# A change to a kernel

A Trainium2 kernel in raw Bass. Each change is traced through the code before it is run; then its result is given, and at the end why.

## The inputs

From the reference program:

~~~python
kernel_name = 'mk_gnn_preln_d2_gnn_r8_53ac95'
~~~

The reference program's inputs, by name, type and shape:

~~~text
x: float32 [6250, 256]
src: int32 [206250]
dst: int32 [206250]
edge_attr_64: float32 [206250, 64]
L0_gnn_W1: float32 [320, 512]
L0_gnn_b1: float32 [512]
L0_gnn_W2: float32 [512, 256]
L0_gnn_b2: float32 [256]
L1_gnn_w_neigh: float32 [256, 256]
L1_gnn_w_self: float32 [256, 256]
L1_gnn_b_self: float32 [256]
~~~

## The kernel

This version passes the check below. Parts that the changes do not touch are left out, as marked.

~~~python
from contextlib import ExitStack
import numpy as np
import concourse.bass as bass
from concourse import mybir
from concourse.alu_op_type import AluOpType as ALU
ACT = mybir.ActivationFunctionType
AX = mybir.AxisListType
F32 = mybir.dt.float32
F16 = mybir.dt.float16
BF16 = mybir.dt.bfloat16
I32 = mybir.dt.int32
U32 = mybir.dt.uint32
P = 128
def gnn_kernel(nc, x, src, dst, edges, w1, b1, w2, b2, wneighT, wselfT, bself, out):
    N, D = x.shape
    E, FE = edges.shape
    HID = w1.shape[1]
    DH = D // P
    HB = HID // P
    CH = 8
    GE = CH * P
    G = -(-E // GE)
    GF = G - 1
    REPEATED = GF * GE - (E - GE)
    G0 = min(G, P)
    G1 = G - G0
    T = 2 * (-(-N // (2 * P)))
    NP = T * P
    TF = N // P
    REST = N - TF * P
    TN = TF + 1
    U = T // 2
    WIN = 48
    NW = -(-N // WIN)
    SLOTS = 6
    PARTS = 3
    FULL = G // SLOTS
    TAIL = G - FULL * SLOTS
    LAG = PARTS - 1
    H0 = 7, 7 + U
    XL = 8
    XPARTS = TF // XL
    SPAN = 3
    BODIES = (FULL - H0[0]) // SPAN
    REMAIN = G - (H0[0] + BODIES * SPAN) * SLOTS
    BESIDE = BODIES
    NEED = -(-4 * P // (SPAN * SLOTS))
    LIMIT = NEED, 4 * P - NEED * SLOTS * H0[0]
    NM = 2 * P
    SL = P
    CB = NP // 2 // P
    CT = P // 2
    KEYS = 2 * TN
    SC = 8
    ST = CT // SC
    BC = SC // 2
    KB = 5
    KEY0 = U // 2 - 3
    NOKEY = 1024.0
    SCALE = 2048.0
    EPS = 1e-5
    assert 0 < TAIL < SLOTS and G1 < P and FULL > H0[1] and U % SPAN == 1 and U % 2 == 1
    assert TF % XL == 0 and XPARTS < H0[0] and FE == 64 and NP >= N + WIN and 2 * P >= NEED * LAG
    assert TN % 4 == 1 and T == TN + 1 and CB % KB == 0 and CB == U and BC * KEYS <= 512
    assert KEY0 == BESIDE + 1 and CB // KB == 5 and E < 2 ** 24
    ctx = ExitStack()
    with ctx:
        def sb(name, shape, dt):
            return ctx.enter_context(nc.sbuf_tensor(name, shape, dt))
        def sem(name):
            return ctx.enter_context(nc.semaphore(name))
        def sems(name, n=2):
            return [sem(f"{name}{q}") for q in range(n)]
        table = nc.dram_tensor("h1_table", (NP, 2 * D), F16).ap()
        xr = sb("xr", [P, T, D], F32)
        hreg = sb("hreg", [P, T, D], F32)
        h0T = hreg[:, :, :].rearrange("p t (h n) -> p t h n", h=DH)
        htab = hreg[:, :, :].rearrange("p t d -> p (t d)").bitcast(F16).rearrange("p (t d) -> p t d", t=T)
        sumT = hreg[:, :, :].rearrange("p t d -> p (t d)").rearrange("p (h n) -> p h n", h=DH)
        areg = sb("areg", [P, NP], F32)
        acc = areg
        adj = areg[:, :].bitcast(BF16)[:, 0:2 * P * TN].rearrange("p (q n h) -> p q n h", q=2, n=P)
        rs1 = sb("rs1", [P, T], F32)
        nm1 = sb("nm1", [P, T], F32)
        cntN = sb("cntN", [P, T], F32)
        invT = sb("invT", [P, T], F32)
        relT = sb("relT", [P, G, CH], F32)
        base = sb("base", [1, G], I32)
        flag = sb("flag", [1, 2], I32)
        kreg = sb("kreg", [P, 2, CB, SL], I32)
        pairs16 = kreg[:, :, :, :].rearrange("p k b s -> p (k b s)").bitcast(F16).rearrange(
            "p (k j d) -> p k j d", k=2, d=2)
        w1a = sb("w1a", [FE, HID], F32)
        w1b = sb("w1b", [P, DH, HID], F32)
        w2s = sb("w2s", [P, HB, D], F32)
        wns = sb("wns", [P, DH, D], F32)
        wss = sb("wss", [P, DH, D], F32)
        b1T = sb("b1T", [P, HB], F32)
        b2bc = sb("b2bc", [P, D], F32)
        bsbc = sb("bsbc", [P, D], F32)
        ident = sb("ident", [P, P], F32)
        ident16 = sb("ident16", [P, P], F16)
        ones = sb("ones", [P, P], F32)
        iota = sb("iota", [P, WIN], F32)
        iota16 = sb("iota16", [P, P], F16)
        below = sb("below", [P, 2, P], F32)
        tiles_before = sb("tiles_before", [T, CB], F32)
        node0 = sb("node0", [P, CB], F32)
        oreg = sb("oreg", [P, 2, KB * SL], F32)
        more = sb("more", [P, 2, KB * SL], F16)
        hbuf = sb("hbuf", [P, 2, 2, D], F32)
        hids = sb("hids", [P, 2, HB, NM], F32)
        deg = sb("deg", [FE, NM], F32)
        h0buf = sb("h0buf", [P, 2, D], F32)
        aggn = sb("aggn", [FE, 2, NM], F32)
        st6 = sb("st6", [P, 2, 2, 6], F32)
        mv = sb("mv", [P, 2, 2, 2], F32)
        ve = sb("ve", [P, 2, 2], F32)
        sd = sb("sd", [P, 2, 2], F32)
        rsq = sb("rsq", [P, 2, 2], F32)
        nmq = sb("nmq", [P, 2, 2], F32)
        epst = sb("epst", [P, 1], F32)
        ln0 = sb("ln0", [P, 6, T], F32)
        viol = sb("viol", [P, 11], F32)
        limit = sb("limit", [P, 2], F32)
        noplace = sb("noplace", [P, CB // KB], F32)
        wstart = sb("wstart", [P, 1], F32)
        relw = sb("relw", [P, CH], F32)
        tot = sb("tot", [T, 1], F32)
        totb = sb("totb", [T, CB], F32)
        startu = sb("startu", [P, CB], U32)
        key, away = oreg[:, 0, :], oreg[:, 1, :]
        wspace = relT[:, :, :].rearrange("p g c -> p (g c)")
        khi = wspace[:, 0:KB * SL].bitcast(I32)
        key16 = [wspace[:, KB * SL:2 * KB * SL].bitcast(F16)[:, 0:KB * SL], more[:, 0, :]]
        lo16 = [wspace[:, KB * SL:2 * KB * SL].bitcast(F16)[:, KB * SL:2 * KB * SL], more[:, 1, :]]
        h16 = hids[:, :, :, :].rearrange("p a b n -> p (a b n)").bitcast(BF16)
        onesrc = h16[:, 0:2 * SC * P].rearrange("p (q c n) -> p q c n", q=2, c=SC)
        onekey = h16[:, 2 * SC * P:2 * SC * (P + KEYS)].rearrange("p (q c k) -> p q c k", q=2, c=SC)
        layer1 = oreg[:, :, :].rearrange("p a b -> p (a b)")
        sumN = layer1[:, 0:D]
        h1buf = layer1[:, D:2 * D]
        bothT = hbuf[:, 1, :, :].rearrange("p k d -> p (k d)")
        finished = [hbuf[:, 0, q, :] for q in range(2)]
        space = kreg[:, :, :, :].rearrange("p k b s -> p (k b s)")
        slot = CH * FE
        words = [space[:, a * slot:b * slot] for a, b in
                 ((0, SLOTS), (SLOTS, SLOTS + PARTS), (SLOTS + PARTS, SLOTS + 2 * PARTS))]
        edg, rest = (v.bitcast(F32).rearrange("p (q c f) -> p q c f", c=CH, f=FE) for v in words[0:2])
        low = words[2].bitcast(BF16).rearrange("p (q c f) -> p q c f", q=PARTS, c=CH)
        edg_top, rest_top = (v.bitcast(BF16).rearrange("p (q c f d) -> p q c f d", c=CH, f=FE, d=2)[:, :, :, :, 1]
                             for v in words[0:2])
        oneh = oreg[:, :, :].rearrange("p a b -> p (a b)").bitcast(BF16)[:, 0:PARTS * CH * WIN].rearrange(
# ... lines 154 to 168 left out
        cpl = [ctx.enter_context(nc.psum_tensor(f"couples{n}", [P, 2, 512], F32)) for n in range(2)]
        bank = [cpl[0][:, 0, :], cpl[0][:, 1, :], cpl[1][:, 0, :], cpl[1][:, 1, :]]
        bank16 = bank[1].bitcast(F16)
        bank += [ctx.enter_context(nc.psum_tensor(f"bank{n}", [P, 512], F32))[:, :] for n in range(4, 8)]
        s_raw = sem("s_raw")
        s_x = sems("s_x_", XPARTS)
        s_w = sem("s_w")
        s_zero = sem("s_zero")
        s_const = sem("s_const")
        s_viol = sem("s_viol")
        s_violT = sem("s_violT")
# ... lines 180 to 262 left out
        def edge_rows(g):
            return edges[bass.ds(g * GE, GE), :].rearrange("(p c) f -> p (c f)", c=CH)
        last_edge_rows = edges[E - GE:E, :].rearrange("(p c) f -> p (c f)", c=CH)
        def in_windows(eng):
            eng.wait_ge(s_flag, 1)
            return eng.value_load(flag[0:1, 0:1], min_val=0, max_val=1) < 1
        def in_places(eng):
            eng.wait_ge(s_flag1, 1)
            return eng.value_load(flag[0:1, 1:2], min_val=0, max_val=1) < 1
        def later(i):
            return not isinstance(i, int) or i > 0
        def group_at(k, j):
            return H0[0] + SPAN * k + j // SLOTS, j % SLOTS
        def loop(eng, body, first, end, step=1):
            with eng.Fori(first, end, step) as i:
                body(i)
        def load_index_table(sp, into, done, v):
            sp.dma_start(into[0:G0, 0, :], v[0:G0 * GE].rearrange("(g j) -> g j", g=G0)).then_inc(done, 16)
            sp.dma_start(into[0:G1 - 1, 1, :], v[G0 * GE:GF * GE].rearrange("(g j) -> g j", g=G1 - 1)).then_inc(done, 16)
            sp.dma_start(into[G1 - 1:G1, 1, :], v[E - GE:E].rearrange("(g j) -> g j", g=1)).then_inc(done, 16)
        def transpose_table(pe, into, tab, c):
            for b, m in ((0, G0), (1, G1)):
                ins = pe.transpose(into[:, b * P:b * P + m],
                                   tab[0:m, b, :].rearrange("g (p c) -> g c p", c=CH)[:, c, :], ident[0:m, 0:m])
            return ins
        def mask_repeated(pool, v):
            return pool.affine_select(out=v, in_=v, compare_op=ALU.is_ge, fill=-NOKEY * 8, base=-REPEATED,
                                      pattern=[[1, CH]] + [[0, 2]] * (len(v.shape) - 2), channel_multiplier=CH)
        def tile_pairs(v, g):
            return v[:, bass.ds(g, 1), :, :].rearrange("p a c d -> p (a c) d")
        def tile_of(v, t):
            return v[:, bass.ds(t, 1), :].rearrange("p a d -> p (a d)")
        block = ctx.enter_context(nc.Block())
        @block.sync
        def _(sp):
            load_index_table(sp, rawi, s_raw, dst)
            with nc.allow_non_contiguous_dma(reason="one index of each group"):
                sp.dma_start(base[0:1, 0:GF], dst[0:GF * GE].rearrange("(g j) -> j g", g=GF)[0:1, :]).then_inc(s_raw, 16)
            sp.dma_start(base[0:1, GF:G], dst[E - GE:E - GE + 1].rearrange("(a b) -> a b", a=1)).then_inc(s_raw, 16)
            def load(i, q, rows_of=None):
                if later(i):
                    sp.wait_ge(s_esum[q], i)
                sp.dma_start(edg[:, q, :, :].rearrange("p c f -> p (c f)"),
                             edge_rows(SLOTS * i + q) if rows_of is None else rows_of).then_inc(s_edges[q], 16)
            for q in range(SLOTS):
                load(0, q)
            def load_x(part):
                t = part * XL
                sp.dma_start(xr[:, t:t + XL, :],
                             x[t * P:(t + XL) * P, :].rearrange("(t p) d -> p t d", p=P)).then_inc(s_x[part], 16)
                if part == XPARTS - 1:
                    sp.dma_start(xr[0:REST, TF, :], x[TF * P:N, :]).then_inc(s_x[part], 16)
            def load_weights():
                sp.dma_start(b2bc[:, :], b2.rearrange("(a n) -> a n", a=1).broadcast_to([P, D])).then_inc(s_w, 16)
                sp.dma_start(bsbc[:, :], bself.rearrange("(a n) -> a n", a=1).broadcast_to([P, D])).then_inc(s_w, 16)
                sp.dma_start(w1a[:, :], w1[0:FE, :]).then_inc(s_w, 16)
                sp.dma_start(w1b[:, :, :], w1[FE:FE + D, :].rearrange("(h p) n -> p h n", p=P)).then_inc(s_w, 16)
                sp.dma_start(w2s[:, :, :], w2.rearrange("(h p) n -> p h n", p=P)).then_inc(s_w, 16)
                sp.dma_start(wns[:, :, :], wneighT.rearrange("(h p) n -> p h n", p=P)).then_inc(s_w, 16)
                sp.dma_start(wss[:, :, :], wselfT.rearrange("(h p) n -> p h n", p=P)).then_inc(s_w, 16)
                with nc.allow_non_contiguous_dma(reason="a bias on the partitions"):
                    sp.dma_start(b1T[:, :], b1.rearrange("(h p) -> p h", p=P)).then_inc(s_w, 16)
            sp.wait_ge(s_zero, 1)
            load_x(0)
            with sp.If(in_windows(sp)):
                def load_slots(i):
                    for q in range(SLOTS):
                        load(i, q)
                for i in range(1, H0[0]):
                    load_slots(i)
                    if i < XPARTS:
                        load_x(i)
                load_weights()
                loop(sp, load_slots, H0[0], FULL)
                for q in range(TAIL - 1):
                    load(FULL, q)
                load(FULL, TAIL - 1, last_edge_rows)
            with sp.Else():
                for part in range(1, XPARTS):
                    load_x(part)
                load_weights()
                def load_any(g, rows_of=None):
                    sp.wait_ge(a_group, g)
                    sp.dma_start(edg[:, 0, :, :].rearrange("p c f -> p (c f)"),
                                 edge_rows(g) if rows_of is None else rows_of).then_inc(a_edges, 16)
                loop(sp, load_any, 1, GF)
                load_any(GF, last_edge_rows)
            with sp.If(in_places(sp)):
                def result(i, q, n=P):
                    sp.wait_ge(s_res, 2 * i + q + 1)
                    sp.dma_start(out[bass.ds((2 * i + q) * P, n), :], finished[q][0:n, :]).then_inc(s_out[q], 16)
                def two(i):
                    result(i, 0)
                    result(i, 1)
                loop(sp, two, 0, TF // 2)
                result(TF // 2, 0, REST)
                sp.wait_ge(s_out[0], 16 * (TF // 2 + 1))
                sp.wait_ge(s_out[1], 16 * (TF // 2))
            with sp.Else():
                sp.wait_ge(s_adj, ST)
                sp.wait_ge(s_tab[0], U // 2 + 1)
                sp.wait_ge(s_tab[1], U // 2)
                sp.dma_start(table.rearrange("(t p) d -> p t d", p=P), htab).then_inc(n_table, 16)
                load_index_table(sp, raw1i[:, 0], n_raw, dst)
                load_index_table(sp, raw1i[:, 1], n_raw, src)
                def any_result(t, n=P):
                    sp.wait_ge(n_res, t + 1)
                    sp.dma_start(out[bass.ds(t * P, n), :], hbuf[0:n, 0, 0, :]).then_inc(n_out, 16)
                loop(sp, any_result, 0, TF)
                any_result(TF, REST)
                sp.wait_ge(n_out, 16 * TN)
        @block.gpsimd
        def _(pool):
            pool.memset(xr[:, TF:T, :], 0.0).then_inc(s_zero, 1)
            pool.memset(viol[:, :], 0.0)
            pool.memset(epst[:, :], EPS)
            pool.memset(ident[:, :], 0.0)
            pool.memset(ones[:, :], 1.0)
            pool.memset(below[:, :, :], 0.0)
            pool.memset(tiles_before[:, :], 0.0)
            pool.iota(iota[:, :], pattern=[[1, WIN]], base=0, channel_multiplier=0,
                      allow_small_or_imprecise_dtypes=True)
            pool.iota(iota16[:, :], pattern=[[1, P]], base=0, channel_multiplier=0,
                      allow_small_or_imprecise_dtypes=True)
            pool.iota(limit[:, :], pattern=[[LIMIT[0] * P, 2]], base=LIMIT[1], channel_multiplier=LIMIT[0],
                      allow_small_or_imprecise_dtypes=True)
            pool.iota(node0[:, :], pattern=[[2 * P, CB]], base=0, channel_multiplier=2,
                      allow_small_or_imprecise_dtypes=True)
            pool.drain()
            pool.affine_select(out=ident[:, :], in_=ident[:, :], compare_op=ALU.not_equal, fill=1.0,
                               base=0, pattern=[[-1, P]], channel_multiplier=1)
            pool.drain()
            pool.tensor_copy(ident16[:, :], ident[:, :])
            for k in range(2):
                pool.affine_select(out=below[:, k, :], in_=below[:, k, :], compare_op=ALU.is_ge, fill=1.0,
                                   base=k * P, pattern=[[-2, P]], channel_multiplier=1)
            pool.affine_select(out=tiles_before[:, :], in_=tiles_before[:, :], compare_op=ALU.is_ge, fill=1.0,
                               base=0, pattern=[[-2, CB]], channel_multiplier=1).then_inc(s_const, 1)
            pool.memset(low[:, :, :, :].rearrange("p q c f -> p (q c f)"), 1.0)
            pool.memset(acc[:, :], 0.0).then_inc(s_const, 1)
            pool.wait_ge(s_idx_act, CH)
            mask_repeated(pool, relP[:, GF, :, :]).then_inc(s_masked, 1)
            def add_b2(u):
                pool.wait_ge(s_h0, 2 * u + 2)
                v = xr[:, bass.ds(2 * u, 2), :]
                pool.tensor_tensor(v, v, b2bc[:, :].unsqueeze(1).broadcast_to([P, 2, D]), ALU.add).then_inc(s_b2, 1)
            def low_of(q):
                return pool.tensor_tensor(low[:, q, :, 0:FE], rest[:, q, :, :], rest_top[:, q, :, :], ALU.subtract)
            with pool.If(in_windows(pool)):
                def low_part(i, q):
                    pool.wait_ge(s_rest[q], i + 1)
                    low_of(q % PARTS).then_inc(s_low[q], 1)
                def low_parts(i):
                    for q in range(SLOTS):
                        low_part(i, q)
                def with_b2(i):
                    low_parts(i)
                    add_b2(i - H0[0])
                loop(pool, low_parts, 0, H0[0])
                pool.wait_ge(s_w, 8 * 16)
                loop(pool, with_b2, H0[0], H0[1])
                loop(pool, low_parts, H0[1], FULL)
                for q in range(TAIL):
                    low_part(FULL, q)
            with pool.Else():
                pool.wait_ge(a_trc, CH)
                mask_repeated(pool, dstT0[:, GF, :]).then_inc(s_masked, 1)
                pool.wait_ge(s_w, 8 * 16)
                loop(pool, add_b2, 0, U)
                def any_low(g):
                    pool.wait_ge(a_rest, g + 1)
                    low_of(0).then_inc(a_low, 1)
                loop(pool, any_low, 0, G)
            pool.wait_ge(s_start, 1)
            for b in range(CB):
                for k, v in enumerate((dst, src)):
                    pool.indirect_dma_start(kreg[:, k, b, :], None, v.rearrange("(e a) -> e a", a=1),
# ... lines 440 to 443 left out
                def add_bs(t):
                    pool.wait_ge(s_h1, t + 1)
                    v = tile_of(xr, t)
                    pool.tensor_tensor(v, v, bsbc[:, :], ALU.add).then_inc(s_bs, 1)
# ... lines 448 to 451 left out
                def any_group(n):
                    pool.wait_ge(n_table, 16)
                    pool.wait_ge(n_stage, n)
                    for c in range(CH):
                        pool.indirect_dma_start(rows[:, c, :], None, table,
                                                bass.IndirectOffsetOnAxis(ap=stage[:, c:c + 1], axis=0)).then_inc(n_rows, 16)
                loop(pool, any_group, 1, G + 1)
        @block.scalar
        def _(act):
# ... lines 461 to 465 left out
            def passes(part):
# ... lines 467 to 475 left out
                for t in range(lo, hi):
                    if t % 8 == 0 and t > lo:
                        act.drain()
                    act.activation(unused[:, t % 8, :], xr[:, t, :], ACT.Square, bias=ln0[:, 1, t:t + 1], scale=1.0,
# ... lines 480 to 485 left out
            def hidden(i, q, own=0):
                if later(i):
                    act.wait_ge(s_outp[q], i)
                for k in range(2):
                    act.wait_ge(s_hidp[q], 2 * i + k + 1)
                    for b in range(2):
                        ins = act.activation(hids[:, q, 2 * k + b, :], bank[4 + k - 2 * q * own][:, b * NM:(b + 1) * NM],
                                             ACT.Relu, bias=b1T[:, 2 * k + b:2 * k + b + 1])
                    ins.then_inc(s_hids[q], 1)
            def sd_of(i, q):
                act.wait_ge(s_var1[q], i + 1)
                act.activation(sd[:, q, :], ve[:, q, :], ACT.Sqrt).then_inc(s_sd1[q], 1)
            def h1(i, q):
                u = 2 * i + q
                act.wait_ge(s_ln1[q], i + 1)
                act.activation(rs1[:, bass.ds(2 * u, 2)], rsq[:, q, :], ACT.Copy)
                act.activation(nm1[:, bass.ds(2 * u, 2)], nmq[:, q, :], ACT.Copy)
                if later(i):
                    act.wait_ge(s_tab[q], i)
                for t in range(2):
                    act.activation(hbuf[:, q, t, :], tile_of(xr, 2 * u + t),
                                   ACT.Relu, bias=nmq[:, q, t:t + 1], scale=rsq[:, q, t:t + 1])
                act.drain()
                act.activation(htab[:, bass.ds(2 * u, 2), 0:D], hbuf[:, q, :, :], ACT.Copy).then_inc(s_hi[q], 1)
            def h0(u):
                if later(u):
                    act.wait_ge(s_h0tr, u)
                else:
                    act.wait_ge(s_ln0, 1)
                for t in range(2):
                    act.activation(h0buf[:, t, :], tile_of(xr, 2 * u + t), ACT.Relu, bias=ln0[:, 5, bass.ds(2 * u + t, 1)],
                                   scale=ln0[:, 4, bass.ds(2 * u + t, 1)]).then_inc(s_h0, 1)
            def copy_h0(u):
                act.wait_ge(s_h0tr, u + 1)
                act.activation(h0T[:, bass.ds(2 * u, 2), :, :],
                               bank[3].rearrange("p (t h n) -> p t h n", t=2, h=DH), ACT.Copy).then_inc(s_h0T, 1)
            with act.If(in_windows(act)):
                def span(k, pairs=SPAN):
                    begun, due = (not isinstance(k, int) or k >= back for back in (1, 2))
                    if due:
                        h1(k - 2, 0)
# ... lines 527 to 556 left out
                def both_h0(u):
                    h0(u)
                    copy_h0(u)
                both_h0(0)
                loop(act, both_h0, 1, U)
                def any_layer0(i):
                    hidden(i, 0)
                    hidden(i, 1)
                    for q in range(2):
                        sd_of(i, q)
                    for q in range(2):
                        h1(i, q)
                any_layer0(0)
                loop(act, any_layer0, 1, BESIDE)
            def copy_keys(n):
                act.wait_ge(s_keytr, n + 1)
                act.activation(pairs16[:, 0, bass.ds(n * KB * P, KB * P), :],
                               bank16[:, 0:KB * P].unsqueeze(2).broadcast_to([P, KB * P, 2]), ACT.Copy).then_inc(s_keyT, 1)
            def copy_places(n):
                act.wait_ge(s_lotr, n + 1)
                act.activation(pairs16[:, 1, bass.ds(n * KB * P, KB * P), :],
                               bank16[:, 0:KB * P].unsqueeze(2).broadcast_to([P, KB * P, 2]), ACT.Copy).then_inc(s_loT, 1)
            def layer0(i, n=None):
                hidden(i, 0)
                hidden(i, 1, own=1)
                if n is not None:
                    copy_keys(n)
                for q in range(2):
                    sd_of(i, q)
                for q in range(2):
                    h1(i, q)
                if n is not None:
                    copy_places(n)
            loop(act, layer0, BESIDE, KEY0)
# ... lines 591 to 601 left out
            def copy_counts(t, par, s):
                act.wait_ge(s_cplp, t * ST + s + 1)
                step = adj[:, par, :, :].rearrange("p n h -> p (n h)")[:, s * SC * KEYS:(s + 1) * SC * KEYS]
                act.activation(step.rearrange("p (a k) -> p a k", a=2),
                               cpl[s % 2][:, :, 0:BC * KEYS], ACT.Copy).then_inc(s_adj, 1)
            def h1_tile(t):
                if later(t):
                    act.wait_ge(s_trp, t)
                act.activation(h1buf[:, :], tile_of(xr, t), ACT.Relu,
                               bias=nm1[:, bass.ds(t, 1)], scale=rs1[:, bass.ds(t, 1)]).then_inc(s_h1, 1)
            def copy_transposed(t):
                act.wait_ge(s_trp, t + 1)
                if later(t):
                    act.wait_ge(s_outq, t)
                act.activation(bothT, bank[6][:, :], ACT.Copy).then_inc(s_trs, 1)
            for s in range(ST):
                copy_counts(0, 0, s)
            with act.If(in_places(act)):
                def tile(t, par, first=False, last=False):
                    if not first and not last:
                        act.wait_ge(s_dense, t)
                    for s in range(ST):
                        if not last:
                            copy_counts(t + 1, 1 - par, s)
                        if s == 1 and not first:
                            h1_tile(t - 1)
                        if s == 3 and not first:
                            copy_transposed(t - 1)
                tile(0, 0, first=True)
# ... lines 631 to 639 left out
            with act.Else():
# ... lines 641 to 644 left out
                def self_part(t):
                    if later(t):
                        act.wait_ge(n_hT, t)
                    act.activation(hbuf[:, 0, 0, :], tile_of(xr, t), ACT.Relu,
                                   bias=nm1[:, bass.ds(t, 1)], scale=rs1[:, bass.ds(t, 1)]).then_inc(n_h, 1)
                    act.wait_ge(n_hT, t + 1)
                    if later(t):
                        act.wait_ge(n_selfp, t)
                    act.activation(hbuf[:, 0, 1, :], bank[4][:, 0:D], ACT.Copy).then_inc(n_hTs, 1)
                self_part(0)
                loop(act, self_part, 1, TN)
                def any_src(g):
                    if later(g):
                        act.wait_ge(n_group, g)
                    act.activation(stage[:, :], tile_of(srcT, g), ACT.Copy).then_inc(n_stage, 1)
# ... lines 660 to 662 left out
                def copy_sums(t):
                    if later(t):
                        act.wait_ge(n_neighp, t)
                    act.activation(hids[:, 0, 0, :].rearrange("p (h n) -> p h n", h=DH),
                                   sumT[:, :, bass.ds(t * P, P)], ACT.Copy).then_inc(n_sumc, 1)
                copy_sums(0)
                loop(act, copy_sums, 1, TN)
        @block.tensor
        def _(pe):
            pe.wait_ge(s_const, 1)
            pe.wait_ge(s_rel, 1)
            for c in range(CH):
                if c >= 2:
                    pe.wait_ge(s_idx_act, c - 1)
                transpose_table(pe, bank[c % 2], relr, c).then_inc(s_idx_tr, 1)
            pe.wait_ge(s_viol, 1)
            pe.transpose(bank[7][0:1, 0:P], viol[:, 0:1], ident[:, :]).then_inc(s_violT, 1)
            def h0tr(u):
                pe.wait_ge(s_h0, 2 * u + 2)
                if later(u):
                    pe.wait_ge(s_h0T, u)
                for t in range(2):
                    for h in range(DH):
                        ins = pe.transpose(bank[3][:, (t * DH + h) * P:(t * DH + h + 1) * P],
                                           h0buf[:, t, h * P:(h + 1) * P], ident[:, :])
                ins.then_inc(s_h0tr, 1)
            def edge_sums(into, q):
                k = q % PARTS
                pe.matmul(into[:, 0:WIN], low[:, k, 0, :], oneh[:, k, 0, :], start=True, stop=False)
                for part in (edg_top[:, q], rest_top[:, k]):
                    for c in range(CH):
                        pe.matmul(into[0:FE, 0:WIN], part[:, c, :], oneh[:, k, c, :], start=False, stop=False)
                for c in range(1, CH):
                    ins = pe.matmul(into[:, 0:WIN], low[:, k, c, :], oneh[:, k, c, :], start=False, stop=(c == CH - 1))
                return ins
            def hidden(i, q, k, own=0):
                u = 2 * i + q
                if k == 0:
                    pe.wait_ge(s_agg[q], i + 1)
                    pe.wait_ge(s_h0T, 2 * i + q + 1)
                if own:
                    pe.wait_ge(s_hids[q], 2 * i + (k - 1))
                elif q == 1:
                    pe.wait_ge(s_hids[0], 2 * i + (k + 1))
                elif later(i):
                    pe.wait_ge(s_hids[1], 2 * i + (k - 1))
                for b in range(2):
                    o = bank[4 + k - 2 * q * own][:, b * NM:(b + 1) * NM]
                    cols = slice((2 * k + b) * P, (2 * k + b + 1) * P)
                    pe.matmul(o, w1a[:, cols], aggn[:, q, :], start=True, stop=False)
                    for h in range(DH):
                        ins = pe.matmul(o, w1b[:, h, cols], h0T[:, bass.ds(2 * u, 2), h, :], start=False, stop=(h == DH - 1))
                ins.then_inc(s_hidp[q], 1)
            def outer(i, q, t):
                if t == 0:
                    if later(i):
                        pe.wait_ge(s_x1[q], i)
                    pe.wait_ge(s_hids[q], 2 * i + 2)
                for b in range(HB):
                    ins = pe.matmul(bank[6 + q][:, t * D:(t + 1) * D], hids[:, q, b, t * P:(t + 1) * P], w2s[:, b, :],
                                    start=(b == 0), stop=(b == HB - 1))
                if t == 1:
                    ins.then_inc(s_outp[q], 1)
            parts = {0: (hidden, 0, 0), 2: (hidden, 0, 1), 4: (hidden, 1, 0), 7: (hidden, 1, 1),
                     9: (outer, 0, 0), 11: (outer, 0, 1), 13: (outer, 1, 0), 16: (outer, 1, 1)}
            with pe.If(in_windows(pe)):
                def group(i, q):
                    pe.wait_ge(s_oneh[q], i + 1)
                    pe.wait_ge(s_low[q], i + 1)
                    if q >= PARTS:
                        pe.wait_ge(s_added[q - PARTS], i + 1)
                    elif later(i):
                        pe.wait_ge(s_added[q - PARTS], i)
                    else:
                        pe.wait_ge(s_idx_act, CH)
                    edge_sums(bank[q % PARTS], q).then_inc(s_esum[q], 1)
                def groups(i):
                    for q in range(SLOTS):
                        group(i, q)
                def span(k, i=None, pairs=SPAN, size=SPAN * SLOTS):
                    for j in range(SPAN * SLOTS):
                        if j < size:
                            group(*group_at(k, j))
                        if i is not None and j in parts:
                            part, a, b = parts[j]
                            part(i, a, b)
                        if j % SLOTS == SLOTS - 1 and j // SLOTS < pairs:
                            h0tr(SPAN * k + j // SLOTS)
                groups(0)
                loop(pe, groups, 1, H0[0])
                pe.wait_ge(s_w, 8 * 16)
                span(0)
                span(1, 0)
                loop(pe, lambda k: span(k, k - 1), 2, BODIES)
                span(BODIES, BODIES - 1, pairs=1, size=REMAIN)
            with pe.Else():
# ... lines 759 to 766 left out
                def any_group(g):
                    with pe.Fori(0, NW) as w:
                        pe.wait_ge(a_low, g + 1)
                        pe.wait_ge(a_oneh, g * NW + w + 1)
                        edge_sums(bank[0], 0).then_inc(a_sum, 1)
                loop(pe, any_group, 0, G)
                pe.wait_ge(s_w, 8 * 16)
                def any_layer0(i):
                    for part, a, b in parts.values():
                        part(i, a, b)
# ... lines 777 to 779 left out
            for t in range(T):
                ins = pe.transpose(bank[0][:, t:t + 1], acc[FE:FE + 1, t * P:(t + 1) * P], ident[FE:FE + 1, FE:FE + 1])
            ins.then_inc(s_cntp, 1)
            pe.wait_ge(s_cnt, 1)
# ... lines 784 to 789 left out
            def key_transposes(n, v, done):
                pe.wait_ge(s_keys, n + 1)
                if done is s_lotr:
                    pe.wait_ge(s_keyT, n + 1)
                elif later(n):
                    pe.wait_ge(s_loT, n)
                for j in range(KB):
                    ins = pe.transpose(bank16[:, j * P:(j + 1) * P], v[:, j * SL:(j + 1) * SL], ident16[:, :])
                ins.then_inc(done, 1)
            def layer0(i, n=None):
                for q in range(2):
                    for k in range(2):
                        hidden(i, q, k, own=1)
                if n is not None:
                    key_transposes(n, key16[n % 2], s_keytr)
                for q in range(2):
                    outer(i, q, 0)
                    outer(i, q, 1)
                if n is not None:
                    key_transposes(n, lo16[n % 2], s_lotr)
            pe.wait_ge(s_hids[1], 2 * BESIDE)
# ... lines 811 to 826 left out
            def couples(t, s):
                n = t * ST + s
                pe.wait_ge(s_one, n + 1)
                if isinstance(n, int) and n < 2:
                    pe.wait_ge(s_loT, CB // KB)
                else:
                    pe.wait_ge(s_adj, n - 1)
                q = s % 2
                for c in range(SC):
                    ins = pe.matmul(cpl[q][:, c // BC, (c % BC) * KEYS:(c % BC + 1) * KEYS], onesrc[:, q, c, :],
                                    onekey[:, q, c, :], start=True, stop=True)
                ins.then_inc(s_cplp, 1)
            def dense(t, par, h0_, h1_):
                for h in range(h0_, h1_):
                    ins = pe.matmul(bank[4 + par], adj[:, par, :, h], htab[:, h, :], start=(h == 0), stop=(h == TN - 1))
                return ins
            def transposes(t):
                pe.wait_ge(s_sumN, t + 1)
                pe.wait_ge(s_h1, t + 1)
                if later(t):
                    pe.wait_ge(s_trs, t)
                for k, v in enumerate((sumN, h1buf)):
                    for h in range(DH):
                        ins = pe.transpose(bank[6][:, (2 * k + h) * P:(2 * k + h + 1) * P], v[:, h * P:(h + 1) * P], ident[:, :])
                ins.then_inc(s_trp, 1)
            def products(t):
                pe.wait_ge(s_trs, t + 1)
                if later(t):
                    pe.wait_ge(s_res, t)
                for k, w in enumerate((wns, wss)):
                    for h in range(DH):
                        ins = pe.matmul(bank[7][:, k * D:(k + 1) * D], bothT[:, (2 * k + h) * P:(2 * k + h + 1) * P],
                                        w[:, h, :], start=(h == 0), stop=(h == DH - 1))
                ins.then_inc(s_outq, 1)
            for s in range(ST):
                couples(0, s)
            with pe.If(in_places(pe)):
                cut = [TN * s // ST for s in range(ST + 1)]
                def tile(t, par, first=False, last=False):
                    pe.wait_ge(s_adj, t * ST + ST)
                    if not first and not (isinstance(t, int) and t == 1):
                        pe.wait_ge(s_sumN, t - 1)
                    for s in range(ST):
                        if not last:
                            couples(t + 1, s)
                        ins = dense(t, par, cut[s], cut[s + 1])
                        if s == 2 and not first:
                            transposes(t - 1)
                        if s == 4 and not first:
                            products(t - 1)
                    ins.then_inc(s_dense, 1)
# ... lines 878 to 887 left out
            with pe.Else():
# ... lines 889 to 896 left out
                def self_part(t):
                    pe.wait_ge(n_h, t + 1)
                    if later(t):
                        pe.wait_ge(n_hTs, t)
                    for h in range(DH):
                        ins = pe.transpose(bank[4][:, h * P:(h + 1) * P], hbuf[:, 0, 0, h * P:(h + 1) * P], ident[:, :])
                    ins.then_inc(n_hT, 1)
                    pe.wait_ge(n_hTs, t + 1)
                    if later(t):
                        pe.wait_ge(n_self, t)
                    for h in range(DH):
# ... lines 908 to 913 left out
                def any_sums(g):
                    with pe.Fori(0, NW) as w:
                        pe.wait_ge(n_rows, 16 * CH * (g + 1))
                        pe.wait_ge(n_oneb, g * NW + w + 1)
                        for h in range(DH):
                            for c in range(CH):
                                for k in range(2):
                                    ins = pe.matmul(bank[0][:, h * WIN:(h + 1) * WIN],
                                                    rows[:, c, k * D + h * P:k * D + (h + 1) * P], oneb[:, c, :],
                                                    start=(c == 0 and k == 0), stop=(c == CH - 1 and k == 1))
                        ins.then_inc(n_sum, 1)
                loop(pe, any_sums, 0, G)
                def neigh(t):
                    pe.wait_ge(n_sumc, t + 1)
                    if later(t):
                        pe.wait_ge(n_res, t)
                    for h in range(DH):
                        ins = pe.matmul(bank[6][:, 0:D], hids[:, 0, 0, h * P:(h + 1) * P], wns[:, h, :],
                                        start=(h == 0), stop=(h == DH - 1))
                    ins.then_inc(n_neighp, 1)
# ... lines 934 to 936 left out
        def _(dve):
# ... lines 938 to 943 left out
            ins.then_inc(s_rel, 1)
            dve.wait_ge(s_const, 1)
            dve.drain()
            for b, m in ((0, G0), (1, G1)):
                dve.tensor_reduce(viol[0:m, 2 * b + 1:2 * b + 2], relr[0:m, b, :], AX.X, ALU.max)
                dve.tensor_reduce(viol[0:m, 2 * b + 2:2 * b + 3], relr[0:m, b, :], AX.X, ALU.min)
                dve.tensor_tensor(viol[0:m, 8 + b:9 + b], limit[0:m, b:b + 1], raw[0:m, b, 0:1], ALU.subtract)
            dve.drain()
            dve.tensor_scalar(viol[:, 5:6], viol[:, 1:2], viol[:, 3:4], float(WIN - 1), ALU.max, ALU.subtract)
            dve.tensor_scalar(viol[:, 6:7], viol[:, 2:3], viol[:, 4:5], -1.0, ALU.min, ALU.mult)
            dve.drain()
            dve.tensor_tensor(viol[:, 7:8], viol[:, 5:6], viol[:, 6:7], ALU.max)
            dve.tensor_tensor(viol[:, 10:11], viol[:, 8:9], viol[:, 9:10], ALU.max)
            dve.drain()
            dve.tensor_tensor(viol[:, 0:1], viol[:, 7:8], viol[:, 10:11], ALU.max).then_inc(s_viol, 1)
            dve.wait_ge(s_violT, 1)
            dve.tensor_reduce(viol[0:1, 7:8], bank[7][0:1, 0:P], AX.X, ALU.max)
            dve.drain()
            dve.tensor_scalar(flag[0:1, 0:1], viol[0:1, 7:8], 0.0, 1.0, ALU.max, ALU.min).then_inc(s_flag, 1)
            def layernorm0():
                dve.wait_ge(s_sd0, 1)
                dve.reciprocal(ln0[:, 4, :], ln0[:, 3, :])
                dve.drain()
                dve.tensor_tensor(ln0[:, 5, :], ln0[:, 4, :], ln0[:, 1, :], ALU.mult).then_inc(s_ln0, 1)
            def add_window(into, start, part):
                v = into[..., bass.ds(start, WIN)]
                return dve.tensor_tensor(v, v, part, ALU.add)
            def in_window(o, rel):
                return dve.tensor_tensor(o, iota[:, :].unsqueeze(1).broadcast_to([P, CH, WIN]),
                                         rel.unsqueeze(2).broadcast_to([P, CH, WIN]), ALU.is_equal)
            def inverse(i, q, half):
                v = deg[:, half * P:(half + 1) * P]
                dve.tensor_scalar(v, acc[FE:P, bass.ds((2 * i + q) * NM + half * P, P)], 1.0, None, ALU.max)
                dve.drain()
                dve.reciprocal(v, v)
            def mean_edges(i, q):
                dve.drain()
                if later(i):
                    dve.wait_ge(s_hidp[q], 2 * i)
                dve.tensor_tensor(aggn[:, q, :], acc[0:FE, bass.ds((2 * i + q) * NM, NM)], deg[:, :],
                                  ALU.mult).then_inc(s_agg[q], 1)
            def add_x(i, q):
                v = xr[:, bass.ds(2 * (2 * i + q), 2), :]
                dve.wait_ge(s_b2, 2 * i + q + 1)
                dve.wait_ge(s_outp[q], i + 1)
                dve.tensor_tensor(v, v, bank[6 + q][:, :].rearrange("p (t d) -> p t d", t=2), ALU.add).then_inc(s_x1[q], 1)
            def stats(i, q):
                dve.drain()
                for t in range(2):
                    dve.bn_stats(st6[:, q, t, :], tile_of(xr, 2 * (2 * i + q) + t))
                dve.drain()
            def variance(i, q):
                dve.drain()
                for t in range(2):
                    dve.bn_aggr(mv[:, q, t, :], st6[:, q, t, :])
                dve.drain()
                dve.tensor_scalar(ve[:, q, :], mv[:, q, :, 1], EPS, None, ALU.add).then_inc(s_var1[q], 1)
            def x1_stats(i, q):
                add_x(i, q)
                stats(i, q)
                variance(i, q)
            def ln1(i, q):
                dve.wait_ge(s_sd1[q], i + 1)
                dve.reciprocal(sd[:, q, :], sd[:, q, :])
                dve.drain()
                dve.tensor_scalar(rsq[:, q, :], sd[:, q, :], SCALE, None, ALU.mult)
                dve.scalar_tensor_tensor(nmq[:, q, :], mv[:, q, :, 0], -SCALE, sd[:, q, :], ALU.mult,
                                         ALU.mult).then_inc(s_ln1[q], 1)
            def low_part(i, q):
                u = 2 * i + q
                dve.wait_ge(s_hi[q], i + 1)
                dve.tensor_tensor(htab[:, bass.ds(2 * u, 2), D:2 * D], hbuf[:, q, :, :], htab[:, bass.ds(2 * u, 2), 0:D],
                                  ALU.subtract).then_inc(s_tab[q], 1)
            def all_means(i, q):
                dve.drain()
                inverse(i, q, 0)
                inverse(i, q, 1)
                mean_edges(i, q)
# ... lines 1022 to 1039 left out
            def layer0(i, n=None, last=False):
                all_means(i + 1, 0)
                if not last:
                    all_means(i + 1, 1)
                x1_stats(i, 0)
                x1_stats(i, 1)
                ln1(i, 0)
                ln1(i, 1)
                if n is not None:
                    keys(n)
                low_part(i, 0)
                low_part(i, 1)
            parts = [(0, 2, ln1, 0), (1, 0, inverse, 0, 0), (2, 2, add_x, 1), (3, 2, low_part, 0), (4, 2, stats, 1),
                     (5, 2, variance, 1), (6, 2, ln1, 1), (7, 0, inverse, 0, 1), (8, 0, mean_edges, 0),
                     (9, 2, low_part, 1), (10, 0, inverse, 1, 0), (12, 0, inverse, 1, 1), (13, 0, mean_edges, 1),
                     (15, 1, add_x, 0), (16, 1, stats, 0), (17, 1, variance, 0)]
            dve.wait_ge(s_const, 2)
            dve.wait_ge(s_masked, 1)
            def rest_of(q):
                return dve.tensor_tensor(rest[:, q % PARTS, :, :], edg[:, q, :, :], edg_top[:, q, :, :], ALU.subtract)
            with dve.If(in_windows(dve)):
                def prepare(i, q):
                    dve.wait_ge(s_edges[q], 16 * (i + 1))
                    rest_of(q).then_inc(s_rest[q], 1)
                    pairs = tile_pairs(relP, SLOTS * i + q)
                    dve.tensor_tensor(oneh[:, q % PARTS, :, :].rearrange("p c (v d) -> p c v d", d=2),
                                      iota16[:, 0:WIN].rearrange("p (v d) -> p v d", d=2).unsqueeze(1)
                                      .broadcast_to([P, CH, WIN // 2, 2]),
                                      pairs.unsqueeze(2).broadcast_to([P, CH, WIN // 2, 2]),
                                      ALU.is_equal).then_inc(s_oneh[q], 1)
                def start_of(i, q):
                    return dve.value_load(base[0:1, bass.ds(SLOTS * i + q, 1)], min_val=0, max_val=N - 1)
                def add(i, q, start=None):
                    if start is None:
                        start = start_of(i, q)
                    dve.wait_ge(s_esum[q], i + 1)
                    if q > 0:
                        dve.wait_ge(s_added[q - 1], i + 1)
                    elif later(i):
                        dve.wait_ge(s_added[SLOTS - 1], i)
                    add_window(acc[:, :], start, bank[q % PARTS][:, 0:WIN]).then_inc(s_added[q], 1)
                def step(i, q, between=()):
                    prepare(i, q)
                    due = (i, q - LAG) if q >= LAG else (i - 1, q + SLOTS - LAG) if later(i) else None
                    start = due and start_of(*due)
                    for part, *which in between:
                        part(*which)
                    if due:
                        add(*due, start)
                def slots(i):
                    for q in range(SLOTS):
                        step(i, q)
# ... lines 1092 to 1094 left out
                def span(k, size=SPAN * SLOTS):
                    for j in range(SPAN * SLOTS):
                        between = [(part, k - back, *which) for at, back, part, *which in parts
                                   if at == j and (not isinstance(k, int) or k >= back)]
                        if j < size:
                            step(*group_at(k, j), between)
                        else:
                            for part, *which in between:
                                part(*which)
# ... lines 1104 to 1116 left out
            with dve.Else():
                layernorm0()
                dve.wait_ge(s_masked, 2)
                def any_group(g):
                    if later(g):
                        dve.wait_ge(a_edges, 16 * g)
                    else:
# ... lines 1124 to 1127 left out
                    with dve.Fori(0, NW) as w:
# ... lines 1129 to 1132 left out
                        dve.wait_ge(a_sum, g * NW + w + 1)
                        add_window(acc[:, :], w * WIN, bank[0][:, 0:WIN])
                        dve.drain()
                    dve.nop().then_inc(a_group, 1)
# ... lines 1137 to 1164 left out
            def twice(n, k):
                return pairs16[:, k, bass.ds(n * SC, SC), :]
            def one_hots(t, s):
                n = t * ST + s
                q = s % 2
                if not isinstance(n, int) or n >= 2:
                    dve.wait_ge(s_cplp, n - 1)
                for o, k, size in ((onesrc, 1, P), (onekey, 0, KEYS)):
                    ins = dve.tensor_tensor(o[:, q, :, :].rearrange("p c (v d) -> p c v d", d=2),
                                            iota16[:, 0:size].rearrange("p (v d) -> p v d", d=2).unsqueeze(1)
                                            .broadcast_to([P, SC, size // 2, 2]),
                                            twice(n, k).unsqueeze(2).broadcast_to([P, SC, size // 2, 2]), ALU.is_equal)
                ins.then_inc(s_one, 1)
# ... lines 1178 to 1186 left out
            with dve.If(in_places(dve)):
                def sum_parts(t, par):
                    dve.wait_ge(s_dense, t + 1)
                    if later(t):
                        dve.wait_ge(s_trp, t)
                    dve.tensor_copy(sumN[:, :], bank[4 + par][:, 0:D])
                    dve.drain()
                    dve.tensor_tensor(sumN[:, :], sumN[:, :], bank[4 + par][:, D:2 * D], ALU.add).then_inc(s_sumN, 1)
                def result(t, i, q):
                    dve.wait_ge(s_outq, t + 1)
                    dve.wait_ge(s_bs, t + 1)
                    if later(i):
                        dve.wait_ge(s_out[q], 16 * i)
                    dve.scalar_tensor_tensor(finished[q], bank[7][:, D:2 * D], 1.0 / SCALE, tile_of(xr, t), ALU.mult, ALU.add)
                    dve.drain()
                    dve.scalar_tensor_tensor(finished[q], bank[7][:, 0:D], invT[:, bass.ds(t, 1)], finished[q],
                                             ALU.mult, ALU.add).then_inc(s_res, 1)
                def tile(t, i, par, first=False, last=False):
                    for s in range(ST):
                        if not last:
                            one_hots(t + 1, s)
                        if s == 1 and not first:
                            sum_parts(t - 1, 1 - par)
                        if s == 6 and not first:
                            result(t - 1, i, 1 - par)
                tile(0, 0, 0, first=True)
# ... lines 1213 to 1221 left out
            with dve.Else():
# ... lines 1223 to 1230 left out
                def self_add(t):
                    dve.wait_ge(n_selfp, t + 1)
                    v = tile_of(xr, t)
                    dve.scalar_tensor_tensor(v, bank[5][:, 0:D], 1.0 / SCALE, v, ALU.mult, ALU.add).then_inc(n_self, 1)
                    dve.drain()
                    dve.tensor_tensor(v, v, bsbc[:, :], ALU.add)
# ... lines 1237 to 1252 left out
                def any_result(t):
                    dve.wait_ge(n_neighp, t + 1)
                    if later(t):
                        dve.wait_ge(n_out, 16 * t)
                    dve.scalar_tensor_tensor(hbuf[:, 0, 0, :], bank[6][:, 0:D], invT[:, bass.ds(t, 1)], tile_of(xr, t),
                                             ALU.mult, ALU.add).then_inc(n_res, 1)
                any_result(0)
                loop(dve, any_result, 1, TN)
_INS = ["x", "src", "dst", "edge_attr_64", "L0_gnn_W1", "L0_gnn_b1", "L0_gnn_W2", "L0_gnn_b2",
        "L1_gnn_w_neigh", "L1_gnn_w_self", "L1_gnn_b_self"]
_TRANSPOSED = ("L1_gnn_w_neigh", "L1_gnn_w_self")
def kernel(**inputs):
# ... lines 1265 to 1270 left out
    for name in _INS:
# ... lines 1272 to 1274 left out
        args.append(nc.dram_tensor(f"in_{name}_dram", a.shape, _mybir.dt.from_np(a.dtype), kind="ExternalInput").ap())
    n, d = inputs["x"].shape
    out = nc.dram_tensor("out_dram", (n, d), _mybir.dt.float32, kind="ExternalOutput").ap()
# ... lines 1278 to 1281 left out
~~~

## The check

Each version is built for the chip and then run in the instruction-level simulator with its race detector on. The run must end, and the outputs must be finite and agree with the reference within bounds. A version can fail by a data race, a semaphore race, a deadlock, NaN or inf, wrong values, a read of memory that it has not written, or a refusal by the build. The simulator fills memory that was never written with NaN and refuses most reads of bytes that still belong to an earlier tile.

## Change 1, to the kernel above

~~~diff
--- before.py
+++ after.py
@@ -90,7 +90,7 @@
         kreg = sb("kreg", [P, 2, CB, SL], I32)
         pairs16 = kreg[:, :, :, :].rearrange("p k b s -> p (k b s)").bitcast(F16).rearrange(
             "p (k j d) -> p k j d", k=2, d=2)
-        w1a = sb("w1a", [FE, HID], F32)
+        w1a = sb("w1a", [P, HID], F32)
         w1b = sb("w1b", [P, DH, HID], F32)
         w2s = sb("w2s", [P, HB, D], F32)
         wns = sb("wns", [P, DH, D], F32)
@@ -112,7 +112,7 @@
         hids = sb("hids", [P, 2, HB, NM], F32)
         deg = sb("deg", [FE, NM], F32)
         h0buf = sb("h0buf", [P, 2, D], F32)
-        aggn = sb("aggn", [FE, 2, NM], F32)
+        aggn = sb("aggn", [P, 2, NM], F32)
         st6 = sb("st6", [P, 2, 2, 6], F32)
         mv = sb("mv", [P, 2, 2, 2], F32)
         ve = sb("ve", [P, 2, 2], F32)
@@ -315,14 +315,14 @@
             def load_weights():
                 sp.dma_start(b2bc[:, :], b2.rearrange("(a n) -> a n", a=1).broadcast_to([P, D])).then_inc(s_w, 16)
                 sp.dma_start(bsbc[:, :], bself.rearrange("(a n) -> a n", a=1).broadcast_to([P, D])).then_inc(s_w, 16)
-                sp.dma_start(w1a[:, :], w1[0:FE, :]).then_inc(s_w, 16)
+                sp.dma_start(w1a[0:FE, :], w1[0:FE, :]).then_inc(s_w, 16)
                 sp.dma_start(w1b[:, :, :], w1[FE:FE + D, :].rearrange("(h p) n -> p h n", p=P)).then_inc(s_w, 16)
                 sp.dma_start(w2s[:, :, :], w2.rearrange("(h p) n -> p h n", p=P)).then_inc(s_w, 16)
                 sp.dma_start(wns[:, :, :], wneighT.rearrange("(h p) n -> p h n", p=P)).then_inc(s_w, 16)
                 sp.dma_start(wss[:, :, :], wselfT.rearrange("(h p) n -> p h n", p=P)).then_inc(s_w, 16)
                 with nc.allow_non_contiguous_dma(reason="a bias on the partitions"):
                     sp.dma_start(b1T[:, :], b1.rearrange("(h p) -> p h", p=P)).then_inc(s_w, 16)
-            sp.wait_ge(s_zero, 1)
+            sp.wait_ge(s_zero, 2)
             load_x(0)
             with sp.If(in_windows(sp)):
                 def load_slots(i):
@@ -374,6 +374,7 @@
         @block.gpsimd
         def _(pool):
             pool.memset(xr[:, TF:T, :], 0.0).then_inc(s_zero, 1)
+            pool.memset(w1a[:, :], 0.0).then_inc(s_zero, 1)
             pool.memset(viol[:, :], 0.0)
             pool.memset(epst[:, :], EPS)
             pool.memset(ident[:, :], 0.0)
@@ -399,6 +400,7 @@
             pool.affine_select(out=tiles_before[:, :], in_=tiles_before[:, :], compare_op=ALU.is_ge, fill=1.0,
                                base=0, pattern=[[-2, CB]], channel_multiplier=1).then_inc(s_const, 1)
             pool.memset(low[:, :, :, :].rearrange("p q c f -> p (q c f)"), 1.0)
+            pool.memset(aggn[:, :, :], 0.0)
             pool.memset(acc[:, :], 0.0).then_inc(s_const, 1)
             pool.wait_ge(s_idx_act, CH)
             mask_repeated(pool, relP[:, GF, :, :]).then_inc(s_masked, 1)
@@ -698,6 +700,8 @@
             def hidden(i, q, k, own=0):
                 u = 2 * i + q
                 if k == 0:
+                    if not later(i) and q == 0:
+                        pe.wait_ge(s_const, 2)
                     pe.wait_ge(s_agg[q], i + 1)
                     pe.wait_ge(s_h0T, 2 * i + q + 1)
                 if own:
@@ -980,7 +984,7 @@
                 dve.drain()
                 if later(i):
                     dve.wait_ge(s_hidp[q], 2 * i)
-                dve.tensor_tensor(aggn[:, q, :], acc[0:FE, bass.ds((2 * i + q) * NM, NM)], deg[:, :],
+                dve.tensor_tensor(aggn[0:FE, q, :], acc[0:FE, bass.ds((2 * i + q) * NM, NM)], deg[:, :],
                                   ALU.mult).then_inc(s_agg[q], 1)
             def add_x(i, q):
                 v = xr[:, bass.ds(2 * (2 * i + q), 2), :]
~~~

### Trace

1. Hunks in order.
 - `w1a` goes from `[FE, HID]` to `[P, HID]`, F32, with FE = 64 and P = 128.
 - `aggn` goes from `[FE, 2, NM]` to `[P, 2, NM]`, with NM = 256.
 - `load_weights`: the w1 DMA now writes `w1a[0:FE, :]`. SP waits for `s_zero` at 2 instead of 1.
 - Pool: a new `memset(w1a[:, :], 0.0)` increments `s_zero`.
 - Pool: a new `memset(aggn[:, :, :], 0.0)` without an increment, between the memsets of `low` and `acc`.
 - PE `hidden`: a wait for `s_const` at 2 when i is the Python integer 0, q is 0 and k is 0.
 - DVE `mean_edges`: the output becomes `aggn[0:FE, q, :]`.
 - Unchanged text with a changed meaning: `pe.matmul(o, w1a[:, cols], aggn[:, q, :], ...)` now contracts over 128 partitions instead of 64.

2. Space. `w1a` holds HID * 4 bytes in a partition and `aggn` holds 2 * 256 * 4 = 2048 bytes, before and after. Only the partition count grows, and a tensor of fewer partitions already reserved its bytes on all 128. The growth is 0 bytes per partition, so no space refusal follows.

3. Shapes of the changed operands. The DMA writes `w1a[0:64, 0:HID]` from `w1[0:64, :]`, equal shapes. `mean_edges` writes [64, 256] from `acc[0:FE, bass.ds(..., NM)]`, [64, 256], and `deg[:, :]`, [64, 256]. Both SBUF inputs start at partition 0, the same quadrant, so the two-quadrant hazard in the Trainium skill's VectorE: DVE Perf Modes does not arise. The matmul has stationary [128, 128] and moving [128, 256], both F32 and both starting at partition 0, with an output of 256 columns in half of a 512-column bank. The next matmuls of the group, on `w1b[:, h, cols]`, already have K = 128. Pool writes SBUF only. All are legal.

4. Values. The product is now the sum over rows 0..63 as before plus rows 64..127. For the latter, `w1a` must hold finite numbers and `aggn` zeros, or the reverse. Do both hold zeros? `w1a` rows 64..127 receive 0.0 from the first memset, and the DMA stops at row 63. `aggn` rows 64..127 receive 0.0 from the second memset for both q, since the memset covers all of `[:, :, :]`. `mean_edges` stops at row 63. The added terms are 0 * 0 = 0 and the sum is unchanged. Neither operand leaves a NaN from unwritten memory.

5. `w1a`: can Pool's memset land after the DMA and wipe the weights? SP runs `sp.wait_ge(s_zero, 2)` before `load_x(0)`. `load_weights()` comes later in both branches of `in_windows(sp)`. The two increments of `s_zero` come from `memset(xr[:, TF:T, :])` and `memset(w1a)`, one each, so value 2 needs both complete. The printed code has no other waiter on `s_zero`. The DMA is therefore issued after the memset has completed. The tail write `xr[0:REST, TF, :]` is still behind the xr memset, because 2 includes it.

6. `w1a` on the PE side: does PE see the memset of rows 64..127? PE runs `pe.wait_ge(s_w, 8 * 16)` before `span(0)` in the windows branch and before `any_layer0` in the other. `load_weights` issues exactly eight DMAs of 16, so 128 requires all of them, and all are issued after SP saw `s_zero` at 2. The chain is memset, `s_zero`, SP, DMA, `s_w`, PE. Rows 64..127 are ordered through it although that DMA does not touch them.

7. `aggn` against DVE: the memset covers rows 0..63 too, so a late memset would erase a mean. DVE runs `dve.wait_ge(s_const, 2)` before `with dve.If(in_windows(dve))`, and every call of `mean_edges` printed lies in spans, `all_means` or `layer0` that run after it. The question is whether `s_const` at 2 covers a memset that carries no increment. The second increment is on `memset(acc[:, :], 0.0)`, the instruction right after the aggn memset on Pool. The Trainium skill's GPSIMD Engine Reference says that a core starts instruction N+1 only after finishing its share of N, and that an instruction completes when all eight cores are done with their writes landed. When acc's memset completes, every core has therefore passed aggn's. The skill's warning concerns a Pool instruction reading what another core wrote. No Pool instruction here reads `aggn` or `w1a`, and the memsets beside them write other tensors.

8. `aggn` rows 64..127 against PE. In the windows branch, `span(1, 0)` calls `hidden(0, 0, 0)` at j = 0. Here `later(0)` is False and q is 0, so `pe.wait_ge(s_const, 2)` is emitted, directly ahead of the `s_agg[0]` wait for 1. The next call with k = 0 is `hidden(0, 1, 0)` at j = 4: no new wait, but the PE stream has already passed the first. A middle trip, `span(k, k - 1)` with k a register, makes `later(i)` True, so no wait is emitted and none is needed, for the same reason. The last, `span(BODIES, BODIES - 1, ...)`, has an integer i above 0, likewise.

9. The Else branch of PE: the call of `any_layer0` with its first index is partly in lines left out. If it began with a register index, the new wait would not be emitted. Even so, `pe.wait_ge(s_agg[q], i + 1)` is met only by `mean_edges`, which follows DVE's wait for `s_const` at 2, so the memset is ordered through DVE as well.

10. Does a wait close a cycle? `s_zero` reaches 2 from the first two Pool instructions, which wait for nothing. `s_const` reaches 2 before Pool's first wait, `pool.wait_ge(s_idx_act, CH)`. PE asks for 2 only inside layer 0, long after its index transposes. The `s_const` waits for 1 are met by the tiles_before increment, and both increments come in order from Pool. No increment was added to `s_const`, so no threshold shifts.

11. Reuse of `aggn` on later trips. `mean_edges(i, q)` for i > 0 waits for `s_hidp[q]` at 2i, the count after both k halves of trip i - 1. For i = 2 that is 4, i.e. k = 0 and 1 of trips 0 and 1. The wider matmul reads the same 256 columns of slot q, now on 128 rows. Rows 64..127 have no writer after the memset, so only rows 0..63 need this wait.

12. Aliases. The printed views lie over `hreg`, `areg`, `kreg`, `hids`, `hbuf`, `oreg`, `relT` and `more`. None lies over `w1a` or `aggn`. Lines 154 to 168, with further views, are left out. No printed line shows a view over either tensor.

13. Weighing. The change pads K with zeros and supplies a writer and an order for each new row. The riskiest new access is PE's read of `aggn` rows 64..127, whose writer has no increment of its own; it is closed by `pool.memset(acc[:, :], 0.0).then_inc(s_const, 1)` with `pe.wait_ge(s_const, 2)`, and a second time through DVE. No fault was found, so the version is forecast to pass.

Verdict before the run: it passes the check (chance of passing: 94 in 100).

### Result

The version passed the check. It also gave the right result on a Trainium2 chip.

## Why change 1 passed

A near version failed with a data race:

~~~text
RaceCondition: Serialization hazard (Pool instruction with Q7 core 4 writing SBUF partitions 64-79 then Pool instruction with Q7 core 0 writing SBUF partitions 64-79): the earlier instruction is Pool instruction #22 and engine Pool is only synchronized with Pool instructions through #17 when the current instruction issues; two Q7 cores both reading, or both writing, the same 16 SBUF partitions at the same time can corrupt data and hang the Pool engine (seen on trn2 hardware). Make the Pool engine wait for the earlier instruction's completion before it issues the current one.
Earlier instruction:
[cut]
~~~

From that version to this one:

~~~diff
--- before.py
+++ after.py
@@ -323,5 +323,5 @@
                 with nc.allow_non_contiguous_dma(reason="a bias on the partitions"):
                     sp.dma_start(b1T[:, :], b1.rearrange("(h p) -> p h", p=P)).then_inc(s_w, 16)
-            sp.wait_ge(s_zero, 1)
+            sp.wait_ge(s_zero, 2)
             load_x(0)
             with sp.If(in_windows(sp)):
@@ -375,4 +375,5 @@
         def _(pool):
             pool.memset(xr[:, TF:T, :], 0.0).then_inc(s_zero, 1)
+            pool.memset(w1a[:, :], 0.0).then_inc(s_zero, 1)
             pool.memset(viol[:, :], 0.0)
             pool.memset(epst[:, :], EPS)
@@ -400,6 +401,5 @@
                                base=0, pattern=[[-2, CB]], channel_multiplier=1).then_inc(s_const, 1)
             pool.memset(low[:, :, :, :].rearrange("p q c f -> p (q c f)"), 1.0)
-            pool.memset(w1a[FE:P, :], 0.0)
-            pool.memset(aggn[FE:P, :, :], 0.0)
+            pool.memset(aggn[:, :, :], 0.0)
             pool.memset(acc[:, :], 0.0).then_inc(s_const, 1)
             pool.wait_ge(s_idx_act, CH)
~~~

The easiest break is on Pool, between neighbouring memsets that nothing separates. The rule comes from the message: two Q7 cores must not write the same 16 partitions at once, and Pool must wait for the earlier instruction's completion. Cores are counted from the operand's start partition.

In the near version, `pool.memset(w1a[FE:P, :], 0.0)` started at partition 64, so its core 0 wrote partitions 64-79. The memset of `low` just before it starts at 0, so there core 4 owns 64-79. That matches the message's core 4 then core 0; the pair is likely `low` and `w1a`, since the instruction text is cut. `aggn[FE:P, :, :]` had the same start, and the `acc` memset after it starts at 0 again.

Here `pool.memset(w1a[:, :], 0.0)` and `pool.memset(aggn[:, :, :], 0.0)` start at partition 0, as do their neighbours. Core 4 alone writes 64-79 in each, in its own order.

Zeroing all rows creates a new duty: the `w1a` memset must precede the weight DMA into `w1a[0:FE, :]`. Its `s_zero` increment and `sp.wait_ge(s_zero, 2)` ensure that. The `aggn` memset precedes DVE's writes through the `acc` memset's increment and `dve.wait_ge(s_const, 2)`.

The trace in hindsight. The forecast was right. Steps 5 to 8 decided it, ordering both memsets before SP, DVE and PE. Step 7 is incomplete: it tested Pool neighbours only for a read of another core's output and noted that they "write other tensors". The message's hazard is by partitions, whichever tensor is written, so the start partition had to be checked; here every one is 0. The clean result agrees with the order through the `acc` memset's increment for the race detector. Step 9 rested partly on left-out lines, though DVE's printed wait covers it. Step 12 left open further views in lines left out; the pass shows no harmful one.

To carry over. When a change adds a Pool memset beside other Pool instructions, compare the start partitions of their operands: where two writes both cover the same 16 partitions, starts of 64 and 0 give them to different cores, even in different tensors, and need a completion wait or an explicit drain between them. If the memset is widened to start at 0, check that later writers of the newly covered rows wait for it.
